# A change to a kernel

A Trainium2 kernel in raw Bass for eight cores. Each change is traced through the code before it is run; then its result is given, and at the end why.

## The inputs

From the reference program:

~~~python
kernel_name = 'mk_adaln_d1_jaxref_r8_b117b3'
~~~

The reference program's inputs, by name, type and shape, before any split over the cores:

~~~text
L0_attn_input_states: float32 [4, 512, 512]
L0_attn_in_proj_w: float32 [18560, 512]
L0_attn_conv_w: float32 [10240, 1, 4]
L0_attn_conv_b: float32 [10240]
L0_attn_dt_bias: float32 [128]
L0_attn_A_log: float32 [128]
L0_attn_D: float32 [128]
L0_attn_norm_w: float32 [8192]
L0_attn_out_w: float32 [512, 8192]
L0_ffn_W_base: float32 [512, 512]
L0_ffn_b_base: float32 [512]
L0_ffn_W_router: float32 [8, 512]
L0_ffn_lora_A: float32 [8, 16, 512]
L0_ffn_lora_B: float32 [8, 512, 16]
L0_c: float32 [4, 512]
L0_wmod: float32 [512, 3072]
~~~

## The kernel

This version passes the check below. Parts that the changes do not touch are left out, as marked.

~~~python
from contextlib import ExitStack
import concourse.bass as bass
from concourse import mybir
F32 = mybir.dt.float32
F16 = mybir.dt.float16
BF16 = mybir.dt.bfloat16
U32 = mybir.dt.uint32
ALU = mybir.AluOpType
ACT = mybir.ActivationFunctionType
AX = mybir.AxisListType
P = 128
NCORES = 8
# ... lines 13 to 16 left out
PRE = PT * P
KT = D // P
H, HP, NS, NG = 128, 64, 128, 8
HG = H // NG
HH = HG // 2
CH = HH * HP
GC = 2 * CH
XB = GC // P
NA = XB + 2
# ... lines 26 to 33 left out
NT = NG * MT
# ... lines 35 to 50 left out
NPB = 3
# ... lines 52 to 79 left out
LAST_O = step_pieces(NT - 1)
# ... lines 81 to 84 left out
def build(nc, x_in, w_in, wdt_in, conv_in, small_in, d_in, nw_in,
          wb_in, bb_in, wlr_in, lb_in, c_in, cr_in, wmod_in, out):
    with ExitStack() as ctx:
        def sb(name, shape, dt=F32):
            return ctx.enter_context(nc.sbuf_tensor(name, shape, dt))
        def sem(name):
            return ctx.enter_context(nc.semaphore(name))
# ... lines 92 to 118 left out
        yin = sb("yin", [P, 2, CH])
# ... lines 120 to 128 left out
        cdec = sb("cdec", [P, H])
        dcol = sb("dcol", [P, H])
        conv_c = sb("conv_c", [P, NG * NA * 5])
        nw64 = sb("nw64", [P, NG * XB])
        sumsq = sb("sumsq", [P, 2, 2])
        rs_tmp = sb("rs_tmp", [P, 2])
        rstd = sb("rstd", [P, 2])
        neghalf = sb("neghalf", [P, PT + MT])
        small = sb("small", [P, 4])
        mod_sb = sb("mod_sb", [P, 6 * KT])
        mod_pre = sb("mod_pre", [P, 2 * KT])
        silu_c = sb("silu_c", [P, KT])
        c_sb = sb("c_sb", [P, KT])
        one = sb("one", [1, 1])
        bn = sb("bn", [P, 6])
        mv = sb("mv", [P, PT + MT, 2])
        ve = sb("ve", [P, PT + MT])
        lnr = sb("lnr", [P, PT + MT])
        iota8 = sb("iota8", [P, NE])
        rt = sb("rt", [P, 12, NE])
        rt_i = sb("rt_i", [P, NE], U32)
        xs = xall[:, 0:2, :].rearrange("p a n -> p (a n)").rearrange("p (t n) -> p t n", t=PT + MT)
        hm_space = xall[:, 4:6, :].rearrange("p a n -> p (a n)")
        hm = [hm_space[:, i * L:(i + 1) * L] for i in range(4)]
        ones = dec[:, 0, 0:PRE]
        wdt_raw = sg[:, 0, :]
# ... lines 155 to 160 stand in the diff
        wmod_sb = [w[:].rearrange("p a n -> p (a n)").bitcast(F32).rearrange("p (k n) -> p k n", k=KT) for w in (wo_hi, wo_lo)]
        f_big = wg_hi[:, 0, :, :, :].rearrange("p h k n -> p (h k n)").bitcast(F32)
        f_big2 = wg_lo[:, 0, :, :, :].rearrange("p h k n -> p (h k n)").bitcast(F32)
        f_wb = f_big[:, 0:KT * D].rearrange("p (k n) -> p k n", k=KT)
        f_wlr = f_big2[:, 0:KT * LR].rearrange("p (k n) -> p k n", k=KT)
        f_lb = f_big2[:, KT * LR:KT * LR + D]
        f_bb = f_big2[:, KT * LR + D:KT * LR + 2 * D]
        f_ga, f_gb = z[:, 0, :], z[:, 1, :]
        f_x = [z[:, 2 + i, :] for i in range(MT)]
        f_x1 = [xall[:, i, 0:D] for i in range(MT)]
        f_xn = [xall[:, i, D:2 * D] for i in range(MT)]
        f_hT = [xall[:, 2 + i, 0:D].rearrange("p (k n) -> p k n", k=KT) for i in range(MT)]
        f_o = [xall[:, 2 + i, D:2 * D] for i in range(MT)]
        f_hw = [BT[:, i, 0:P] for i in range(MT)]
        f_hwT = [BT[:, i, P:2 * P] for i in range(MT)]
        banks = [ctx.enter_context(nc.psum_tensor(f"bank{i}", [P, 512], F32)) for i in range(8)]
        proj = banks[0:NPB]
        xbank, gbank, sbank, ybank, obank = banks[NPB:8]
        ln_bank = (proj[0], proj[1], xbank, gbank)
        c_ld, cr_ld, wdt_ld, small_ld, conv_ld, nw_ld, d_ld = (sem(n) for n in ("c_ld", "cr_ld", "wdt_ld", "small_ld", "conv_ld", "nw_ld", "d_ld"))
        x_ld = [sem(f"x_ld{t}") for t in range(PT + MT)]
        wmod_ld = [[sem(f"wmod_ld{i}{h}") for h in "ab"] for i in range(2)]
        raw_ld = [sem(f"raw_ld{i}") for i in range(NR)]
        lo_done = [sem(f"lo_done{i}") for i in range(NR)]
        dec_ld = [sem(f"dec_ld{i}") for i in range(ND)]
        const_ready, silu_step, modps_done, modc_done, pre_ready, rows_done = (
            sem(n) for n in ("const_ready", "silu_step", "modps_done", "modc_done", "pre_ready", "rows_done"))
# ... lines 188 to 195 stand in the diff
            sem(n) for n in ("hi_done", "blk_done", "blk_free", "tap0_done", "tap_done", "xc_done"))
        tx_done, tx_free, tg_done, tg_free = (sem(n) for n in ("tx_done", "tx_free", "tg_done", "tg_free"))
        is_done, is_free, state_scaled, px_done = (sem(n) for n in ("is_done", "is_free", "state_scaled", "px_done"))
        arg_done, exp_done, s_done, shi_done, slo_done = (sem(n) for n in ("arg_done", "exp_done", "s_done", "shi_done", "slo_done"))
        xdt_done, xw_done, xhi_done, xlo_done, xd_done = (sem(n) for n in ("xdt_done", "xw_done", "xhi_done", "xlo_done", "xd_done"))
        intra_done, ysum_done, yall_done, sg_done, gm_done, sq_done = (
            sem(n) for n in ("intra_done", "ysum_done", "yall_done", "sg_done", "gm_done", "sq_done"))
        rs_step, rstd_done, gn_done, ghi_done, out_done, acc_done = (
            sem(n) for n in ("rs_step", "rstd_done", "gn_done", "ghi_done", "out_done", "acc_done"))
        fw_ld, fx_ld, fg_ld, out_st = (sem(n) for n in ("fw_ld", "fx_ld", "fg_ld", "out_st"))
        fxm_done, fx1_done, fbn_done, fmv_done, fve_done, flnr_done, fxn_done, fT_done, fh_done, fbb_done = (
            sem(n) for n in ("fxm_done", "fx1_done", "fbn_done", "fmv_done", "fve_done", "flnr_done", "fxn_done", "fT_done", "fh_done", "fbb_done"))
        flr_done, frt_step, fexp_done, fhw_done, fhwT_ps, fhwT_done, fo_ps, fom_done, fo_done = (
            sem(n) for n in ("flr_done", "frt_step", "fexp_done", "fhw_done", "fhwT_ps", "fhwT_done", "fo_ps", "fom_done", "fo_done"))
        blk = ctx.enter_context(nc.Block())
        def heads(ap, n):
            return ap.unsqueeze(2).to_broadcast([P, HH, n])
        def hview(ap, n):
            return ap.rearrange("p (h n) -> p h n", n=n)
        def half(ap, h):
            return hview(ap[:, h * CH:(h + 1) * CH], HP)
        def col(T, arr, h):
            return cols[:, T % MT, T // MT, arr, h * HH:(h + 1) * HH]
        def head_cols(v, g, h):
            return v[:, g * HG + h * HH:g * HG + (h + 1) * HH]
        def conv_w(g, j, k):
            o = (g * NA + j) * 5 + k
            return conv_c[:, o:o + 1]
# ... lines 224 to 255 left out
        def piece_parts(p):
# ... lines 257 to 265 left out
            for i in range(2):
                k = 2 * p[2] + i
                res.append((wo_hi[:, k, :], wo_lo[:, k, :], r[:, i * D:(i + 1) * D], nw64[:, p[1] * XB + k:p[1] * XB + k + 1]))
            return res
        def split_lo(dve, V, p):
            i = PIDX[p]
            dve.wait_ge(hi_done, i + 1)
            parts = piece_parts(p)
            for q, (hi, lo, r, scale) in enumerate(parts):
                ins = V.scalar_tensor_tensor(lo, r, scale, hi, op0=ALU.mult, op1=ALU.subtract)
                if q == len(parts) - 1:
                    ins.then_inc(lo_done[i % NR], 1)
        def scores_rest(eng, e, T, h):
            eng.wait_ge(shi_done, 2 * T + h + 1)
            e.tensor_tensor(s_lo[:, h, :], dec_buf(T, h), s_hi[:, h, :], ALU.subtract).then_inc(slo_done, 1)
# ... lines 281 to 286 left out
        def _(sp):
            def load_piece(p):
                i = PIDX[p]
                wait_pos(sp, lo_done[i % NR], i // NR)
                sp.dma_start(raw[:, i % NR, :], w_in[i]).then_inc(raw_ld[i % NR], 16)
            def load_dec(T, h):
                if T >= NT:
                    return
                if T == 0:
                    sp.wait_ge(cum_st, 16)
                u = 2 * T + h
                wait_pos(sp, slo_done, u - ND + 1)
                src = cum_dram.rearrange("m (g f h) i -> m g f (h i)", g=NG, f=2)[T % MT, T // MT, h, :]
                sp.dma_start(dec_buf(T, h), src.partition_broadcast(P)).then_inc(dec_ld[u % ND], 16)
            def load_wmod(n):
                if n in (2, 3):
                    sp.wait_ge(modc_done, n - 1)
                if n in (4, 5):
                    sp.wait_ge(modps_done, n - 3)
                src = wmod_in[n].rearrange("p (k n) -> p k n", k=KT)
                for k in range(0, KT, KT // 2):
                    sp.dma_start(wmod_sb[n % 2][:, k:k + KT // 2, :], src[:, k:k + KT // 2, :]).then_inc(wmod_ld[n % 2][2 * k // KT], 16)
            xv = x_in.rearrange("(t p) d -> p t d", p=P)
            for t in range(PT + MT):
                sp.dma_start(xs[:, t, :], xv[:, t, :]).then_inc(x_ld[t], 16)
            def decay_consts():
                sp.wait_ge(cols_done, 3)
                sp.dma_start(cdec_dram.rearrange("(o g h) -> o g h", o=1, g=NG), cols[P - 1:P, 0, :, 2, :]).then_inc(cdec_st, 16)
                sp.wait_ge(cdec_st, 16)
                sp.dma_start(cdec[:], cdec_dram.partition_broadcast(P)).then_inc(cdec_ld, 16)
            def gate_rows(T):
                if T != 1:
                    return
                sp.wait_ge(gate_step, 8)
                sp.dma_start(gate_dram.rearrange("(o i) d -> o i d", o=1), acc[0:1, :, :]).then_inc(gate_st, 16)
            def piece(T, i):
                q = step_pieces(T)
                if T < NT - 2 and (2 if T == 0 else 0) <= i < len(q):
                    load_piece(q[i])
            def last_pieces(T):
                if T != NT - 2:
                    return
                for p in step_pieces(NT - 1):
                    load_piece(p)
            def end_loads(T):
                if T != NT - 2:
                    return
                sp.wait_ge(blk_done, gate_pos(NT - 3, 1) + 1)
                for dst, src in ((f_wb, wb_in), (f_wlr, wlr_in), (f_lb, lb_in), (f_bb, bb_in.partition_broadcast(P))):
                    sp.dma_start(dst, src).then_inc(fw_ld, 16)
                sp.wait_ge(xc_done, NBLK)
                sp.wait_ge(tx_done, x_block(NBLK - 1) + 1)
                sp.wait_ge(gate_st, 16)
                for i, dst in enumerate((f_ga, f_gb)):
                    sp.dma_start(dst, gate_dram[i].partition_broadcast(P)).then_inc(fg_ld, 16)
                for i in range(MT):
                    sp.dma_start(f_x[i], x_in[PRE + i * P:PRE + (i + 1) * P, :]).then_inc(fx_ld, 16)
# ... lines 344 to 354 stand in the diff
                load_piece(PRO_PIECES[4])
                load_wmod(5)
                load_piece(PRO_PIECES[5])
                sp.dma_start(dcol[:], d_in.partition_broadcast(P)).then_inc(d_ld, 16)
                load_piece(PRO_PIECES[6])
                load_piece(PRO_PIECES[7])
                load_piece(PRO_PIECES[8])
                load_piece(PRO_PIECES[9])
                load_piece(PRO_PIECES[10])
                load_piece(PRO_PIECES[11])
                load_dec(0, 0)
                load_piece(step_pieces(0)[0])
                load_dec(0, 1)
                load_piece(step_pieces(0)[1])
                decay_consts()
            def step(T):
                gate_rows(T)
                load_dec(T + 1, 0)
                piece(T, 0)
                piece(T, 1)
                piece(T, 2)
                load_dec(T + 1, 1)
                piece(T, 3)
                piece(T, 4)
                piece(T, 5)
                piece(T, 6)
# ... lines 381 to 389 left out
            for i in range(MT):
                sp.wait_ge(fo_done, i + 1)
                sp.dma_start(out[i * P:(i + 1) * P, :], f_o[i]).then_inc(out_st, 16)
            sp.wait_ge(out_st, 16 * MT)
        @blk.tensor
        def _(pe):
            mm, tr = nc.tensor.matmul, nc.tensor.transpose
            def three(out_ap, pairs, n_k, parts=None):
                for k in range(n_k):
# ... lines 399 to 401 left out
                    mm(out_ap, ah, bh, start=(k == 0), stop=False)
                    mm(out_ap, ah, bl, start=False, stop=False)
                    last = mm(out_ap, al, bh, start=False, stop=(k == n_k - 1))
# ... lines 405 to 426 left out
            def scores(T):
# ... lines 428 to 432 left out
                mm(xbank[:, 0:P], BT[:, g % 2, PRE + m * P:PRE + (m + 1) * P], CT[:, g % 2, m * P:(m + 1) * P], start=True, stop=True).then_inc(tx_done, 1)
# ... lines 434 to 442 left out
            def out_half(T, h):
                if T < 0:
                    return
                pe.wait_ge(tg_free, 2 * T + h + 1)
                if h == 0:
                    wait_pos(pe, acc_done, T)
                    if T == 0:
                        pe.wait_ge(rows_done, 2)
                hb = XB // 2
                for k in range(h * hb, h * hb + hb):
                    if T % MT == 0 and k % 2 == 0:
                        wait_split(pe, ("o", T // MT, k // 2))
                    mm(obank[:, :], gT_hi[:, k, :], wo_hi[:, k, :], start=(k == 0), stop=False)
                    mm(obank[:, :], gT_hi[:, k, :], wo_lo[:, k, :], start=False, stop=False)
                    r = mm(obank[:, :], gT_lo[:, k, :], wo_hi[:, k, :], start=False, stop=(k == XB - 1))
                if h == 1:
                    r.then_inc(out_done, 1)
            def out_product(T):
                out_half(T, 0)
                out_half(T, 1)
            def is_bank(key):
                wait_pos(pe, is_free, ISPOS[key])
            def inter(T, h):
# ... lines 466 to 468 left out
                mm(sbank[:, :], CT[:, g % 2, m * P:(m + 1) * P], state[:, g % 2, h * CH:(h + 1) * CH], start=True, stop=True).then_inc(is_done, 1)
            def prefix_state(g, h):
# ... lines 471 to 478 left out
                for t in range(PT):
                    r = mm(sbank[:, :], Btok[:, g % 2, t, :], pre_x(t)[:, h * CH:(h + 1) * CH], start=(t == 0), stop=(t == PT - 1))
                r.then_inc(is_done, 1)
            def tile_state(g, h):
                is_bank(("st", g, h))
                pe.wait_ge(xw_done, 2 * g + h + 1)
                mm(sbank[:, :], Btok[:, g % 2, PT, :], xw[:, h, :], start=True, stop=True).then_inc(is_done, 1)
# ... lines 486 to 520 left out
                    g_transposes(T - 1, 0)
                if m == 1:
                    g_transposes(T - 1, 0)
                gate(T, 1)
                x_transposes(s + 2 - LAG)
                if m == 0:
                    tile_state(g, 0)
                if m == 0:
                    g_transposes(T - 1, 1)
                if m == 1:
                    g_transposes(T - 1, 1)
                project(s + 3)
                intra(T, 1)
                if m == 0:
                    tile_state(g, 1)
                else:
                    prefix_state(g + 1, 0)
                project(s + 4)
                x_transposes(s + 3 - LAG)
                out_product(T - 1)
                x_transposes(s + 4 - LAG)
            def modulation(n):
                if n == 2:
                    pe.wait_ge(silu_step, 2)
                wait_pos(pe, rows_done, n - 2)
                for i in range(2):
                    pe.wait_ge(wmod_ld[n % 2][i], 16 * (n // 2 + 1))
# ... lines 548 to 553 stand in the diff
                    pe.wait_ge(xn_done, PT + MT)
                for t in range(PT + MT):
                    r = tr(ln_bank[k][:, t * P:(t + 1) * P], xs[:, t, k * P:(k + 1) * P], ident[:])
# ... lines 557 to 562 stand in the diff
                pe.wait_ge(rows_done, 2)
                for m in range(MT):
                    for a, arr in enumerate((2, 0, 3, 1)):
                        r = tr((gbank, sbank)[m][:, a * P:(a + 1) * P], hm[arr][:, PRE + m * P:PRE + (m + 1) * P], ident[:])
                    r.then_inc(dtT_done, 1)
                for t in range(PT):
# ... lines 569 to 574 stand in the diff
                modulation(2)
                project(0)
                project(1)
                modulation(3)
                project(2)
                project(3)
                project(4)
                x_transposes(0)
                x_transposes(1)
                project(5)
                x_transposes(2)
                project(6)
                x_transposes(3)
                project(7)
                x_transposes(4)
                project(8)
                dt_transposes()
                x_transposes(5)
                project(9)
                x_transposes(6)
                project(10)
                x_transposes(7)
                project(11)
                x_transposes(8)
                x_transposes(9)
                scores(0)
            lead()
            pe.wait_ge(cols_done, 3)
# ... lines 603 to 610 left out
            def ffn_router(i):
# ... lines 612 to 616 left out
                for k in range(KT):
                    pe.wait_ge(fh_done, KT * i + k + 1)
                    r = mm((sbank, ybank)[i][:, 0:LR], f_hT[i][:, k, :], f_wlr[:, k, :], start=(k == 0), stop=(k == KT - 1))
                r.then_inc(flr_done, 1)
            def ffn_base(i):
                pe.wait_ge(sg_done, 2 * NT)
                pe.wait_ge(fh_done, KT * (i + 1))
                for k in range(KT):
                    mm(proj[i][:, :], f_hT[i][:, k, :], f_wb[:, k, :], start=(k == 0), stop=False)
# ... lines 626 to 630 left out
            def ffn_lora(i):
                pe.wait_ge(fhwT_done, i + 1)
                mm(proj[i][:, :], f_hwT[i], f_lb, start=False, stop=True).then_inc(fo_ps, 1)
            def tail():
                gate(NT - 2, 0)
                inter(NT - 2, 0)
                intra(NT - 2, 0)
                prefix_state(NG - 1, 1)
                scores(NT - 1)
                inter(NT - 2, 1)
                g_transposes(NT - 3, 0)
                gate(NT - 2, 1)
                tile_state(NG - 1, 0)
                g_transposes(NT - 3, 1)
                intra(NT - 2, 1)
                tile_state(NG - 1, 1)
                out_half(NT - 3, 0)
                out_half(NT - 3, 1)
                inter(NT - 1, 0)
                gate(NT - 1, 0)
                intra(NT - 1, 0)
                inter(NT - 1, 1)
                g_transposes(NT - 2, 0)
                gate(NT - 1, 1)
                g_transposes(NT - 2, 1)
                intra(NT - 1, 1)
                out_half(NT - 2, 0)
                out_half(NT - 2, 1)
                g_transposes(NT - 1, 0)
# ... lines 660 to 667 stand in the diff
                ffn_router(1)
                ffn_base(1)
                ffn_lora(0)
                ffn_turn(1)
                ffn_lora(1)
            for T in range(NT - MT):
                step(T)
            tail()
        @blk.scalar
        def _(act):
            A = nc.scalar.activation
            def split_hi(p):
                i = PIDX[p]
                act.wait_ge(raw_ld[i % NR], 16 * (i // NR + 1))
                if p[0] == "x":
                    q = p[1] * NPAIR + p[2]
                    if q >= NXP:
                        act.wait_ge(blk_done, PPOS[("A", 2 * (q - NXP) + 1)] + 1)
                elif p[0] == "g":
                    if p[1] >= 2:
                        act.wait_ge(blk_done, gate_pos(MT * (p[1] - 2) + MT - 1, p[2]) + 1)
                else:
                    if p[1] == 0:
                        act.wait_ge(modc_done, 4)
                    wait_pos(act, out_done, MT * p[1])
                    act.wait_ge(nw_ready, 1)
# ... lines 694 to 712 left out
            def silu(n):
# ... lines 714 to 723 left out
                A(dst, z[:, n % NZ, lo:w], ACT.Silu).then_inc(xc_done, 1)
# ... lines 725 to 746 left out
            def gate_silu(T, h):
# ... lines 748 to 750 left out
                A(sg[:, h, :], proj[pos % NPB][:, :], ACT.Silu, scale=1.0 / WS).then_inc(sg_done, 1)
# ... lines 752 to 763 left out
            def decay_arg(T, h):
                if T >= NT:
                    return
                if T == 0:
                    act.wait_ge(cols_done, 3)
# ... lines 769 to 775 left out
            def decay(T, h):
                if T >= NT:
                    return
                act.wait_ge(arg_done, 2 * T + h + 1)
                A(dec_buf(T, h), dec_buf(T, h), ACT.Exp, scale=-1.0).then_inc(exp_done, 1)
            def s_head(T, h):
                if T >= NT:
                    return
                u = 2 * T + h
                act.wait_ge(s_done, u + 1)
                wait_pos(act, intra_done, u - 1)
                A(s_hi[:, h, :], dec_buf(T, h), ACT.Copy).then_inc(shi_done, 1)
# ... lines 788 to 797 left out
            def step(T):
# ... lines 799 to 811 left out
                s_head(T, 1)
                tap0(s + 1)
                silu(s)
                norm(T - 1)
                x_evac(s + 1 - LAG)
                heads_of(1)
                gate_silu(T, 0)
                tap0(s + 2)
                gT_head(T - 1, 0)
                heads_of(2)
                heads_of(3)
                x_head(T + 1, 0)
                gT_head(T - 1, 1)
                x_evac(s + 2 - LAG)
                x_evac(s + 3 - LAG)
                tap0(s + 3)
                silu(s + 1)
                gate_silu(T, 1)
                silu(s + 2)
                heads_of(4)
                heads_of(5)
                squares(T, 0)
                heads_of(6)
                tap0(s + 4)
                silu(s + 3)
                decay(T + 1, 0)
                x_evac(s + 4 - LAG)
                decay_arg(T + 1, 1)
# ... lines 840 to 847 stand in the diff
                act.wait_ge(wdt_ld, 16)
                A(dtw_hi.rearrange("p k n -> p (k n)"), wdt_raw, ACT.Copy, scale=WS).then_inc(dtw_step, 1)
            def dt_a():
                act.wait_ge(small_ld, 16)
                A(small[:, 3:4], small[:, 1:2], ACT.Exp).then_inc(dtp, 1)
            def h_full(k):
                if k == 0:
                    act.wait_ge(pre_ready, 2)
                act.wait_ge(lnT_done, k + 1)
                A(z[:, k, 0:PRE], ln_bank[k][:, 0:PRE], ACT.Identity, bias=mod_pre[:, k:k + 1], scale=mod_pre[:, KT + k:KT + k + 1]).then_inc(hf_done[k], 1)
                A(z[:, k, PRE:L], ln_bank[k][:, PRE:L], ACT.Identity, bias=mod_sb[:, k:k + 1], scale=mod_sb[:, KT + k:KT + k + 1]).then_inc(hf_done[k], 1)
            def h_high(k):
                act.wait_ge(hf_done[k], 2)
                A(hT_hi[:, k, :], z[:, k, :], ACT.Copy).then_inc(hhi_done, 1)
            def dt_bias():
                act.wait_ge(dtps_done, 1)
                A(hm[0], sbank[:, :], ACT.Identity, bias=small[:, 0:1], scale=1.0 / WS).then_inc(dtp, 1)
            def dt_exp():
                act.wait_ge(dtp, 2)
                A(hm[1], hm[0], ACT.Abs).then_inc(dtp, 1)
                act.wait_ge(dtp, 3)
                A(hm[1], hm[1], ACT.Exp, scale=-1.0).then_inc(dtp, 1)
            def dt_ln():
                act.wait_ge(dtc_done, 1)
                A(hm[2], hm[2], ACT.Ln).then_inc(dtp, 1)
                act.wait_ge(dtp, 6)
                A(hm[3], hm[2], ACT.Exp, scale=-1.0).then_inc(dtp, 1)
            def dt_decays():
                act.wait_ge(scan_done, 3)
                A(hm[3][:, PRE:L], hm[2][:, PRE:L], ACT.Exp, scale=-1.0).then_inc(dlast_done, 1)
                act.dma_start(cum_dram.rearrange("m h i -> h m i"), hm[2][:, PRE:L].rearrange("p (m i) -> p m i", m=MT)).then_inc(cum_st, 16)
                act.wait_ge(scan_done, 5)
                A(hm[1], hm[1], ACT.Exp).then_inc(dtp, 1)
                A(hm[0][:, PRE:L], hm[0][:, PRE:L], ACT.Copy, scale=XS).then_inc(dlast_done, 1)
# ... lines 882 to 890 stand in the diff
                h_full(2)
                h_high(2)
                h_high(3)
                split_hi(PRO_PIECES[0])
                split_hi(PRO_PIECES[1])
                split_hi(PRO_PIECES[2])
                dt_bias()
                dt_exp()
                tap0(0)
                copy_row(2)
                dt_ln()
                copy_row(5)
                tap0(1)
                silu(0)
                split_hi(PRO_PIECES[3])
                tap0(2)
                tap0(3)
                x_evac(0)
                silu(1)
                tap0(4)
                x_evac(1)
                split_hi(PRO_PIECES[4])
                silu(2)
                dt_decays()
                tap0(5)
                x_evac(2)
# ... lines 917 to 921 left out
                x_evac(4)
                split_hi(PRO_PIECES[5])
                tap0(7)
                silu(6)
                split_hi(PRO_PIECES[6])
                x_evac(5)
                split_hi(PRO_PIECES[7])
                tap0(8)
                tap0(9)
                split_hi(PRO_PIECES[8])
                x_evac(6)
                split_hi(PRO_PIECES[9])
                silu(7)
                silu(8)
                tap0(10)
                x_evac(7)
                x_head(0, 0)
                split_hi(PRO_PIECES[10])
                split_hi(PRO_PIECES[11])
                tap0(11)
                x_evac(8)
                silu(9)
                decay_arg(0, 0)
                x_evac(9)
                silu(10)
                decay(0, 0)
# ... lines 948 to 958 stand in the diff
            def ffn_columns(i):
                act.wait_ge(fT_done, i + 1)
                for k in range(KT):
                    A(f_hT[i][:, k, :], (xbank, gbank)[i][:, k * P:(k + 1) * P], ACT.Identity,
                      bias=mod_sb[:, 3 * KT + k:3 * KT + k + 1], scale=mod_sb[:, 4 * KT + k:4 * KT + k + 1]).then_inc(fh_done, 1)
            def ffn_exp(i):
                act.wait_ge(frt_step, 12 * i + 2)
                A(rt[:, 2, :], rt[:, 1, :], ACT.Exp, accum_out=rt[:, 3, 3:4]).then_inc(fexp_done, 1)
            def ffn_turned(i):
                act.wait_ge(fhwT_ps, i + 1)
                A(f_hwT[i], obank[:, i * P:(i + 1) * P], ACT.Copy).then_inc(fhwT_done, 1)
            def tail():
                decay_arg(NT - 1, 0)
                squares(NT - 3, 1)
                s_head(NT - 2, 1)
                norm(NT - 3)
                gate_silu(NT - 2, 0)
                x_head(NT - 2, 1)
                gT_head(NT - 3, 0)
                x_head(NT - 1, 0)
                decay_arg(NT - 1, 1)
                gate_silu(NT - 2, 1)
# ... lines 981 to 993 stand in the diff
                split_hi(LAST_O[2])
                split_hi(LAST_O[3])
                gT_head(NT - 2, 1)
                squares(NT - 1, 0)
                gate_silu(NT - 1, 1)
                squares(NT - 1, 1)
                exp_table()
                norm(NT - 1)
                gT_head(NT - 1, 0)
                gT_head(NT - 1, 1)
                ffn_columns(0)
                ffn_exp(0)
                ffn_columns(1)
                ffn_exp(1)
                ffn_turned(0)
                ffn_turned(1)
            for T in range(NT - MT):
                step(T)
            tail()
        @blk.vector
        def _(dve):
            V = nc.vector
            def tap(n, s):
                if block(n) is None:
                    return
                g, j = BLOCKS[n]
# ... lines 1020 to 1052 left out
            def y_inter(T, h):
# ... lines 1054 to 1057 left out
                V.tensor_tensor(hview(yin[:, h, :], HP), hview(sbank[:, :], HP), heads(col(T, 2, h), HP), ALU.mult).then_inc(is_free, 1)
            def prefix_state(g, h):
# ... lines 1060 to 1062 left out
                V.tensor_copy(state[:, g % 2, h * CH:(h + 1) * CH], sbank[:, :]).then_inc(is_free, 1)
            def tile_state(g, h):
# ... lines 1065 to 1067 left out
                V.tensor_tensor(st, st, sbank[:, :], ALU.add).then_inc(is_free, 1)
# ... lines 1069 to 1073 left out
            def mask_scores(T):
                if T >= NT:
                    return
                if T == 0:
                    dve.wait_ge(const_ready, 7)
# ... lines 1079 to 1099 left out
            def mod_columns(n):
                if n == 0:
                    dve.wait_ge(silu_step, 1)
                w = wmod_sb[n % 2]
                for c in range(KT):
# ... lines 1105 to 1107 left out
                    r = V.scalar_tensor_tensor(w[:, c, :], w[:, c, :], 1.0, silu_row, op0=ALU.mult, op1=ALU.mult, accum_out=mod_sb[:, k:k + 1])
# ... lines 1109 to 1150 left out
            def step(T):
# ... lines 1152 to 1154 left out
                def rest_of(i):
                    if q[i] is not None:
                        split_lo(dve, V, q[i])
# ... lines 1158 to 1202 left out
                if DVE_LAST <= T + 1 < NT:
                    scores_rest(dve, V, T + 1, 0)
# ... lines 1205 to 1208 left out
            V.memset(ones, 1.0).then_inc(const_ready, 1)
            V.memset(neghalf[:], -0.5).then_inc(const_ready, 1)
            V.memset(one[:], 1.0).then_inc(const_ready, 1)
# ... lines 1212 to 1224 left out
            def dtw_low():
                dve.wait_ge(wdt_ld, 16)
                dve.wait_ge(dtw_step, 1)
                V.scalar_tensor_tensor(dtw_lo.rearrange("p k n -> p (k n)"), wdt_raw, WS, dtw_hi.rearrange("p k n -> p (k n)"),
                                       op0=ALU.mult, op1=ALU.subtract).then_inc(dtw_step, 1)
# ... lines 1230 to 1244 left out
            def conv_scale():
                dve.wait_ge(conv_ld, 16)
                cc = conv_c[:].rearrange("p (n f) -> p n f", f=5)
                V.tensor_scalar(cc[:, :, 0:4], cc[:, :, 0:4], 1.0 / WS, None, ALU.mult).then_inc(conv_ready, 1)
            def norm_scale():
                dve.wait_ge(nw_ld, 16)
                V.tensor_scalar(nw64[:], nw64[:], WS, None, ALU.mult).then_inc(nw_ready, 1)
            def dt_log1p(i):
                if i == 0:
                    dve.wait_ge(dtp, 4)
                    V.tensor_scalar(hm[2], hm[1], 1.0, None, ALU.add).then_inc(dtp, 1)
                elif i == 1:
                    dve.wait_ge(dtp, 5)
                    V.scalar_tensor_tensor(hm[1], hm[2], -1.0, hm[1], op0=ALU.add, op1=ALU.subtract).then_inc(dtc_done, 1)
                elif i == 2:
                    dve.wait_ge(dtc_done, 1)
                    dve.wait_ge(dtp, 7)
                    V.tensor_tensor(hm[1], hm[1], hm[3], ALU.mult).then_inc(dtp, 1)
                elif i == 3:
                    dve.wait_ge(dtp, 8)
                    V.tensor_tensor(hm[1], hm[2], hm[1], ALU.subtract).then_inc(dtp, 1)
                elif i == 4:
                    dve.wait_ge(dtp, 9)
                    V.scalar_tensor_tensor(hm[0], hm[0], 0.0, hm[1], op0=ALU.max, op1=ALU.add).then_inc(dtp, 1)
                elif i == 5:
                    dve.wait_ge(dtp, 10)
                    V.tensor_scalar(hm[1], hm[0], small[:, 3:4], None, ALU.mult).then_inc(dtp, 1)
            def dt_scan():
                dve.wait_ge(dtp, 11)
                dve.wait_ge(const_ready, 3)
                for a, b in [(0, PRE)] + [(PRE + m * P, PRE + (m + 1) * P) for m in range(MT)]:
                    V.tensor_tensor_scan(hm[2][:, a:b], ones[:, 0:b - a], hm[1][:, a:b], 0.0, ALU.mult, ALU.add).then_inc(scan_done, 1)
            def dt_last():
                dve.wait_ge(scan_done, 3)
                pre_v, main_v = hm[2][:, 0:PRE], hm[2][:, PRE:L].rearrange("p (m i) -> p m i", m=MT)
                V.tensor_scalar(hm[1][:, 0:PRE], pre_v, pre_v[:, PRE - 1:PRE], None, ALU.subtract).then_inc(scan_done, 1)
                V.tensor_tensor(hm[1][:, PRE:L].rearrange("p (m i) -> p m i", m=MT), main_v, main_v[:, :, P - 1:P].to_broadcast([P, MT, P]), ALU.subtract).then_inc(scan_done, 1)
            def dt_weights():
                dve.wait_ge(dtp, 12)
                V.scalar_tensor_tensor(hm[1][:, 0:PRE], hm[1][:, 0:PRE], small[:, 2:3], hm[0][:, 0:PRE], op0=ALU.mult, op1=ALU.mult).then_inc(dlast_done, 1)
            def lay_columns():
                for m in range(MT):
                    dve.wait_ge(dtT_done, m + 1)
                    dst = cols[:, m].rearrange("p g a h -> p a g h")
                    src = (gbank, sbank)[m][:, :].rearrange("p (a g h) -> p a g h", a=4, g=NG)
                    V.tensor_scalar(dst[:, 0:1], src[:, 0:1], -1.0, None, ALU.mult)
                    V.tensor_copy(dst[:, 1:4], src[:, 1:4]).then_inc(cols_done, 1)
                dve.wait_ge(dtT_done, 3)
                V.tensor_copy(pw[:].rearrange("p t n -> p (t n)"), ybank[:, 0:PT * P]).then_inc(cols_done, 1)
            def lead():
# ... lines 1295 to 1311 left out
                split_lo(dve, V, PRO_PIECES[0])
                split_lo(dve, V, PRO_PIECES[1])
                dt_log1p(0)
                split_lo(dve, V, PRO_PIECES[2])
# ... lines 1316 to 1333 left out
                split_lo(dve, V, PRO_PIECES[3])
# ... lines 1335 to 1344 left out
                split_lo(dve, V, PRO_PIECES[4])
# ... lines 1346 to 1349 left out
                split_lo(dve, V, PRO_PIECES[5])
                lay_columns()
                split_lo(dve, V, PRO_PIECES[6])
# ... lines 1353 to 1358 left out
                split_lo(dve, V, PRO_PIECES[7])
# ... lines 1360 to 1363 left out
                split_lo(dve, V, PRO_PIECES[8])
                tap(10, 2)
                split_lo(dve, V, PRO_PIECES[9])
                tap(10, 3)
                split_lo(dve, V, PRO_PIECES[10])
                tap(11, 1)
                tap(11, 2)
                split_lo(dve, V, PRO_PIECES[11])
# ... lines 1372 to 1376 left out
            def route(i):
                lr = (sbank, ybank)[i]
                def router(n_, ins):
                    ins.then_inc(frt_step, 1)
                    dve.wait_ge(frt_step, 12 * i + n_)
                dve.wait_ge(flr_done, i + 1)
                router(1, V.max(rt[:, 0, :], lr[:, H:LR]))
                router(2, V.tensor_scalar(rt[:, 1, :], rt[:, 0, :], rt[:, 0, 0:1], None, ALU.subtract))
                router(3, V.max_index(rt_i[:], rt[:, 0, :], lr[:, H:LR]))
                router(4, V.tensor_copy(rt[:, 6, :], rt_i[:]))
                dve.wait_ge(fexp_done, i + 1)
                router(5, V.reciprocal(rt[:, 3, 0:1], rt[:, 3, 3:4]))
                router(6, V.tensor_scalar(rt[:, 5, 0:2], rt[:, 2, 0:2], rt[:, 3, 0:1], None, ALU.mult))
                router(7, V.tensor_tensor(rt[:, 3, 1:2], rt[:, 5, 0:1], rt[:, 5, 1:2], ALU.add))
                router(8, V.reciprocal(rt[:, 3, 2:3], rt[:, 3, 1:2]))
                router(9, V.tensor_scalar(rt[:, 7, 0:2], rt[:, 5, 0:2], rt[:, 3, 2:3], 2.0, ALU.mult, ALU.mult))
                router(10, V.tensor_scalar(rt[:, 8, :], iota8[:], rt[:, 6, 0:1], rt[:, 7, 0:1], ALU.is_equal, ALU.mult))
                router(11, V.tensor_scalar(rt[:, 9, :], iota8[:], rt[:, 6, 1:2], rt[:, 7, 1:2], ALU.is_equal, ALU.mult))
                router(12, V.tensor_tensor(rt[:, 10, :], rt[:, 8, :], rt[:, 9, :], ALU.add))
                V.tensor_tensor(f_hw[i].rearrange("p (e r) -> p e r", e=NE), lr[:, 0:H].rearrange("p (e r) -> p e r", e=NE),
                                rt[:, 10, :].unsqueeze(2).to_broadcast([P, NE, R]), ALU.mult).then_inc(fhw_done, 1)
            def ffn_out(i):
                dve.wait_ge(fo_ps, i + 1)
                dve.wait_ge(fbb_done, 1 + MT)
                V.tensor_tensor(f_o[i], proj[i][:, :], f_gb, ALU.mult).then_inc(fom_done, 1)
                dve.wait_ge(fom_done, i + 1)
                V.tensor_tensor(f_o[i], f_o[i], f_x1[i], ALU.add).then_inc(fo_done, 1)
            def tail():
                weigh(NT - 2, 1)
                y_inter(NT - 2, 0)
                prefix_state(NG - 1, 1)
                mask_scores(NT - 1)
                scores_rest(dve, V, NT - 2, 1)
                y_all(NT - 2, 0)
                gate_product(dve, V, NT - 2, 0)
                y_inter(NT - 2, 1)
                gT_rest(NT - 3, 0)
                tile_state(NG - 1, 0)
                gT_rest(NT - 3, 1)
                y_all(NT - 2, 1)
                tile_state(NG - 1, 1)
                gate_product(dve, V, NT - 2, 1)
                weigh(NT - 1, 0)
                scores_rest(dve, V, NT - 1, 0)
# ... lines 1421 to 1430 stand in the diff
                split_lo(dve, V, LAST_O[2])
                y_all(NT - 1, 1)
                split_lo(dve, V, LAST_O[3])
                gate_product(dve, V, NT - 1, 1)
                gT_rest(NT - 2, 1)
                mixed_so_far(0)
                mixed_so_far(1)
                mixed(0)
                gT_rest(NT - 1, 0)
# ... lines 1440 to 1449 stand in the diff
            for T in range(NT - MT):
                step(T)
            tail()
        @blk.gpsimd
        def _(pool):
            G = nc.gpsimd
            def x_dt(T, h):
                if T >= NT:
                    return
                g, m = divmod(T, MT)
                u = 2 * T + h
                if m == 0:
                    pool.wait_ge(tx_free, last_x(g, h) + 1)
                wait_pos(pool, xlo_done, u - 1)
                G.tensor_tensor(hview(xdt[:, h, :], HP), half(main_x(g, m), h), heads(col(T, 1, h), HP), ALU.mult).then_inc(xdt_done, 1)
                if m == 0:
                    if g >= 1:
                        pool.wait_ge(is_done, ISPOS[("st", g - 1, h)] + 1)
                    pool.wait_ge(xdt_done, u + 1)
                    G.tensor_tensor(hview(xw[:, h, :], HP), hview(xdt[:, h, :], HP), heads(col(T, 3, h), HP), ALU.mult).then_inc(xw_done, 1)
            def x_rest(T, h):
                if T >= NT:
                    return
                pool.wait_ge(xhi_done, 2 * T + h + 1)
                G.tensor_tensor(xdt_lo[:, h, :], xdt[:, h, :], xdt_hi[:, h, :], ALU.subtract).then_inc(xlo_done, 1)
            def prefix_x(h):
# ... lines 1476 to 1485 left out
            def y_sum(T, h):
# ... lines 1487 to 1489 left out
                G.tensor_tensor(gh, gh, yin[:, h, :], ALU.add).then_inc(ysum_done, 1)
# ... lines 1491 to 1498 left out
            def s_rest(T, h):
                if T < DVE_LAST:
                    scores_rest(pool, G, T, h)
# ... lines 1502 to 1532 left out
            G.memset(ident[:], 0.0).then_inc(const_ready, 1)
            pool.wait_ge(const_ready, 4)
            G.affine_select(out=ident[:], in_=ident[:], compare_op=ALU.not_equal, fill=1.0, base=0, pattern=[[-1, P]], channel_multiplier=1).then_inc(const_ready, 1)
            G.memset(tri[:], SS).then_inc(const_ready, 1)
            pool.wait_ge(const_ready, 6)
            G.affine_select(out=tri[:], in_=tri[:], compare_op=ALU.is_ge, fill=0.0, base=0, pattern=[[1, P]], channel_multiplier=-1).then_inc(const_ready, 1)
# ... lines 1539 to 1547 left out
            pool.wait_ge(cols_done, 3)
# ... lines 1549 to 1662 left out
~~~

## The check

Each version is built for the chip and then run in the instruction-level simulator with its race detector on. The run must end, and the outputs must be finite and agree with the reference within bounds. A version can fail by a data race, a semaphore race, a deadlock, NaN or inf, wrong values, a read of memory that it has not written, or a refusal by the build. The simulator fills memory that was never written with NaN and refuses most reads of bytes that still belong to an earlier tile.

## Change 1, to the kernel above

~~~diff
--- before.py
+++ after.py
@@ -155,6 +155,7 @@
         def mod_row(m):
             return acc[0:1, (m == 5) * 1, :]
         silu_row = yin[:, 0, :]
+        c_row = yin[0:1, 1, :]
         gate_tmp = [state[0:1, 1, i * CH:(i + 1) * CH] for i in range(2)]
         dtw_hi = s_hi[:, 0, 0:KT * H].rearrange("p (k n) -> p k n", k=KT)
         dtw_lo = s_lo[:, 0, 0:KT * H].rearrange("p (k n) -> p k n", k=KT)
@@ -188,8 +189,8 @@
         bn_done, mv_done, ve_done, lnr_done, xn_done, lnT_done, hhi_done, hlo_done = (
             sem(n) for n in ("bn_done", "mv_done", "ve_done", "lnr_done", "xn_done", "lnT_done", "hhi_done", "hlo_done"))
         hf_done = [sem(f"hf_done{k}") for k in range(KT)]
-        dtw_step, dtps_done, dtp, scan_done, dlast_done, dtT_done, cols_done, dtc_done = (
-            sem(n) for n in ("dtw_step", "dtps_done", "dtp", "scan_done", "dlast_done", "dtT_done", "cols_done", "dtc_done"))
+        crow_done, dtw_step, dtps_done, dtp, scan_done, dlast_done, dtT_done, cols_done, dtc_done = (
+            sem(n) for n in ("crow_done", "dtw_step", "dtps_done", "dtp", "scan_done", "dlast_done", "dtT_done", "cols_done", "dtc_done"))
         cum_st, cdec_st, cdec_ld, gate_st, gate_step = (sem(n) for n in ("cum_st", "cdec_st", "cdec_ld", "gate_st", "gate_step"))
         conv_ready, nw_ready = sem("conv_ready"), sem("nw_ready")
         hi_done, blk_done, blk_free, tap0_done, tap_done, xc_done = (
@@ -344,11 +345,13 @@
             def lead():
                 load_wmod(0)
                 load_wmod(1)
-                sp.dma_start(nw64[:], nw_in).then_inc(nw_ld, 16)
+                sp.dma_start(wdt_raw, wdt_in).then_inc(wdt_ld, 16)
                 load_piece(PRO_PIECES[0])
+                sp.dma_start(conv_c[:], conv_in).then_inc(conv_ld, 16)
                 load_piece(PRO_PIECES[1])
                 load_wmod(2)
                 load_piece(PRO_PIECES[2])
+                sp.dma_start(nw64[:], nw_in).then_inc(nw_ld, 16)
                 load_piece(PRO_PIECES[3])
                 load_wmod(3)
                 load_wmod(4)
@@ -548,6 +551,10 @@
                 for k in range(KT):
                     r = mm(obank[0:1, :], silu_c[:, k:k + 1], wmod_sb[n % 2][:, k, :], start=(k == 0), stop=(k == KT - 1))
                 r.then_inc(modps_done, 1)
+            def spread_c():
+                pe.wait_ge(const_ready, 5)
+                pe.wait_ge(cr_ld, 16)
+                mm(sbank[:, :], ones[0:1, 0:P], c_row, start=True, stop=True).then_inc(crow_done, 1)
             def ln_transposes(k):
                 if k == 0:
                     pe.wait_ge(const_ready, 5)
@@ -557,6 +564,7 @@
                 r.then_inc(lnT_done, 1)
             def dt_product():
                 pe.wait_ge(dtw_step, 2)
+                pe.wait_ge(silu_step, 1)
                 three(sbank[:, :], lambda k: (dtw_hi[:, k, :], dtw_lo[:, k, :], hT_hi[:, k, :], hT_lo[:, k, :]), KT, hlo_done).then_inc(dtps_done, 1)
             def dt_transposes():
                 pe.wait_ge(dlast_done, 4)
@@ -569,6 +577,7 @@
                     r = tr(ybank[:, t * P:(t + 1) * P], hm[1][:, t * P:(t + 1) * P], ident[:])
                 r.then_inc(dtT_done, 1)
             def lead():
+                spread_c()
                 for k in range(KT):
                     ln_transposes(k)
                 dt_product()
@@ -660,8 +669,8 @@
                 g_transposes(NT - 1, 1)
                 out_half(NT - 1, 0)
                 ffn_transposes(0)
+                out_half(NT - 1, 1)
                 ffn_router(0)
-                out_half(NT - 1, 1)
                 ffn_base(0)
                 ffn_transposes(1)
                 ffn_turn(0)
@@ -840,8 +849,8 @@
                 s_head(T + 1, 0)
                 decay(T + 1, 1)
             def silu_both():
-                act.wait_ge(cr_ld, 16)
-                A(silu_row, silu_row, ACT.Silu).then_inc(silu_step, 1)
+                act.wait_ge(crow_done, 1)
+                A(silu_row, sbank[:, :], ACT.Silu).then_inc(silu_step, 1)
                 act.wait_ge(c_ld, 16)
                 A(silu_c[:], c_sb[:], ACT.Silu).then_inc(silu_step, 1)
             def dtw_high():
@@ -882,9 +891,9 @@
                 act.wait_ge(dtp, 12)
                 A(hm[1][:, PRE:L], hm[1][:, PRE:L], ACT.Copy, scale=1.0 / XS).then_inc(dlast_done, 1)
             def lead():
+                silu_both()
                 dtw_high()
                 dt_a()
-                silu_both()
                 h_full(0)
                 h_high(0)
                 h_high(1)
@@ -948,11 +957,9 @@
                 decay_arg(0, 1)
                 decay(0, 1)
                 s_head(0, 0)
-            act.dma_start(silu_row, cr_in.partition_broadcast(P)).then_inc(cr_ld, 16)
+            act.dma_start(c_row, cr_in.rearrange("(o d) -> o d", o=1)).then_inc(cr_ld, 16)
             act.dma_start(c_sb[:], c_in).then_inc(c_ld, 16)
             act.dma_start(small[:, 0:3], small_in).then_inc(small_ld, 16)
-            act.dma_start(wdt_raw, wdt_in).then_inc(wdt_ld, 16)
-            act.dma_start(conv_c[:], conv_in).then_inc(conv_ld, 16)
             lead()
             def exp_table():
                 A(mod_pre[:, 0:1], neghalf[:, 0:1], ACT.Exp)
@@ -981,13 +988,13 @@
                 gT_head(NT - 3, 1)
                 squares(NT - 2, 0)
                 decay(NT - 1, 0)
+                decay(NT - 1, 1)
                 s_head(NT - 1, 0)
                 squares(NT - 2, 1)
-                decay(NT - 1, 1)
                 split_hi(LAST_O[0])
                 x_head(NT - 1, 1)
+                s_head(NT - 1, 1)
                 norm(NT - 2)
-                s_head(NT - 1, 1)
                 gate_silu(NT - 1, 0)
                 gT_head(NT - 2, 0)
                 split_hi(LAST_O[1])
@@ -1421,10 +1428,10 @@
                 accumulate(NT - 3)
                 weigh(NT - 1, 1)
                 y_inter(NT - 1, 0)
-                split_lo(dve, V, LAST_O[0])
+                scores_rest(dve, V, NT - 1, 1)
                 y_inter(NT - 1, 1)
                 y_all(NT - 1, 0)
-                scores_rest(dve, V, NT - 1, 1)
+                split_lo(dve, V, LAST_O[0])
                 gate_product(dve, V, NT - 1, 0)
                 gT_rest(NT - 2, 0)
                 split_lo(dve, V, LAST_O[1])
@@ -1440,10 +1447,10 @@
                 gT_rest(NT - 1, 1)
                 ffn_stats(0)
                 ffn_norm(0)
-                route(0)
                 mixed(1)
                 ffn_stats(1)
                 ffn_norm(1)
+                route(0)
                 route(1)
                 ffn_out(0)
                 ffn_out(1)
~~~

### Trace

1. Hunks in order.
- Setup: new view `c_row = yin[0:1, 1, :]`; new semaphore `crow_done`.
- SP lead: `wdt_raw` and `conv_c` loads are added here; `nw64` moves behind `load_wmod(2)` and `load_piece(PRO_PIECES[2])`.
- PE lead: `spread_c` writes `sbank` first; `dt_product` gains `pe.wait_ge(silu_step, 1)`.
- PE tail: `out_half(NT - 1, 1)` goes before `ffn_router(0)`.
- ACT lead: `silu_both` comes first and reads `sbank`; the row load becomes a one-partition DMA; the wdt and conv DMAs leave this queue.
- ACT tail: `decay(NT - 1, 1)` goes before `s_head(NT - 1, 0)`; `s_head(NT - 1, 1)` before `norm(NT - 2)`.
- DVE tail: `scores_rest(NT-1,1)` and `split_lo(LAST_O[0])` swap places; `route(0)` moves behind `ffn_norm(1)`.

2. Shapes of the new product. HG = 128/8 = 16, HH = 8, CH = 8*64 = 512, so `c_row` is [1, 512]. `ones[0:1, 0:P]` is [1, 128]. Contraction is 1, output [128, 512] fp32, which is exactly one 2 KiB bank. Both operands start at partition 0. The DMA source was legal as `cr_in.partition_broadcast(P)` into [P, 512], so `cr_in` is one row of 512; `rearrange("(o d) -> o d", o=1)` gives [1, 512]. The value is 1.0 * c with one term and `start=True`, so each partition gets c.

3. Are both operands written before PE reads? `c_row` is filled by the ACT-issued DMA, and `pe.wait_ge(cr_ld, 16)` needs the full increment. `ones` is the first of three DVE memsets. `const_ready` reaches 4 only with three DVE increments plus the Pool memset; Pool waits for 4 before the `affine_select` that gives 5. So value 5 includes `ones`.

4. Is `silu_row` right? ACT waits `crow_done` 1, attached to the matmul itself, then reads all of `sbank` and writes `yin[:, 0, :]`. The DMA wrote half 1, a different range. ACT reading PSUM as fp32 is legal. DVE's `mod_columns(0)` waits `silu_step` 1, incremented by that activation.

5. Can PE overwrite `sbank` while ACT reads it? Between are `ln_transposes`, whose banks are `ln_bank = (proj[0], proj[1], xbank, gbank)`, not `sbank`. `modulation` writes `obank`. The next `sbank` writer is `dt_product`, and it now has `pe.wait_ge(silu_step, 1)`. The first increment of `silu_step` is the `sbank` reader and the second is a later activation on the same strict FIFO queue, so 1 cannot come from the wrong one. `modulation(2)` still waits for 2.

6. Does a start cycle arise? ACT stops at `crow_done`; PE needs `cr_ld` and `const_ready` 5. The `cr_ld` DMA is issued on ACT before `lead()`. The memsets wait only on each other. ACT then goes to `dtw_high`, which waits on `wdt_ld` from SP, issued after `load_wmod(0)` and `load_wmod(1)`; for n = 0, 1 that helper has no wait. The wait is reachable.

7. Later reuse of the two operand regions. `ones` lies in `dec`, overwritten by `load_dec(0, 0)`, which waits `cum_st`; that store is issued in ACT `dt_decays`, behind the `crow_done` wait. The matmul read is ordered. `yin[:, 1, :]` is next written by `y_inter(0, 1)` from an `inter` product; PE completes matmuls in program order, so its `is_done` covers `spread_c`.

8. SP lead order. `conv_c` comes after piece 0, which has position 0 and thus no earlier slot to wait for. `nw64` is now behind `load_wmod(2)`, which waits `modc_done` 1. Could DVE sit in `norm_scale` at `nw_ld` before doing `mod_columns(0)`? That would close a cycle. The DVE calls of `norm_scale` and `mod_columns` are in left-out lines, so this stays open. On ACT, `nw_ready` is needed only for an "o" piece, and `silu_both` precedes all splits. No printed line shows the cycle.

9. ACT tail. `decay(NT - 1, 1)` waits `arg_done` 2NT; `decay_arg(NT - 1, 1)` is earlier in the same tail. `exp_done` order stays h = 0 then 1, so counts keep their meaning. `s_head(NT - 1, 1)` has u = 2NT - 1: it waits `s_done` 2NT and `intra_done` 2NT - 2, that is `intra(NT - 2, 1)`. DVE reaches `weigh(NT - 1, 1)` after `scores_rest(NT-1,0)` and `accumulate(NT - 3)`; PE has `out_half(NT - 3, 1)` after `intra(NT - 2, 1)`. These use `norm(NT - 3)`, already issued, not `norm(NT - 2)`. The first PE user of `norm(NT - 2)` is `g_transposes(NT - 2, 0)`, later.

10. DVE `scores_rest(NT-1,1)` now blocks `y_inter(NT - 1, 1)` until `shi_done` 2NT. ACT before that head has `split_hi(LAST_O[0])`, needing `out_done` MT*(NG-1) = NT - 2 if MT = 2, met by `out_half(NT - 3, 1)`, and `x_head(NT - 1, 1)`, fed by Pool. Pool's tail order is left out; no printed wait makes `x_dt(NT - 1, 1)` need `y_inter(NT - 1, 1)`. `slo_done` keeps its order 2NT - 1, 2NT.

11. `split_lo(LAST_O[0])` later: its first PE reader is `out_half(NT - 2, 0)` with `wait_split`. It sits after `y_all(NT - 1, 0)`, whose product `intra(NT - 1, 0)` is ahead of `out_half(NT - 2, 0)` on PE. If few raw slots made `LAST_O[1]` wait for it, ACT's `split_hi(LAST_O[1])` comes after `s_head(NT - 1, 1)`, so DVE still gets there.

12. End phase. PE: `ffn_transposes(0)`, `out_half(NT - 1, 1)`, `ffn_router(0)`. DVE: `gT_rest(NT - 1, 1)`, stats and norm 0, `mixed(1)`, stats and norm 1, `route(0)`. `mixed(1)` needs the last output half, which sits behind transposes fed by `ffn_norm(0)`: present. `route(0)` needs `flr_done` 1; `ffn_router(0)` needs `fh_done` 1..4 from `ffn_columns(0)`: present. ACT `ffn_exp(0)` waits `frt_step` 2 and gets it from `route(0)`, which depends on nothing of `ffn_columns(1)`. `ffn_transposes(1)` now gets its norm earlier. No cycle.

13. Data there: `rt` is used by `route(0)` then `route(1)` in the same order, with `frt_step` waits of 12*i + n. `f_xn[1]` is in `xall`, apart from `rt` and `BT`. `ffn_turned(0)` reads `obank` only after `ffn_turn(0)`, which needs the routed `f_hw[0]`; that now comes after `mixed(1)` has read `obank`, a stronger order. The router's own entry waits are left out, but `sbank` has no new user here.

14. Weighing. The riskiest new access is ACT's `sbank` read against `dt_product`, closed by `pe.wait_ge(silu_step, 1)`; the operand reads close by `cr_ld` and `const_ready` 5. What remains is the unseen place of `norm_scale` against the later `nw64` load, which would be a deadlock. The forecast is a pass.

Verdict before the run: it passes the check (chance of passing: 81 in 100).

### Result

The version passed the check. It also gave the right result on a Trainium2 chip.

## Why change 1 passed

A near version failed with a semaphore race:

~~~text
SemaphoreRace: PE (I-368) waits for semaphore $128 const_ready >= 1, which can be met by Pool (I-7771) (incremented it to 1) and also by DVE (I-6024) (incremented it to 2), DVE (I-6025) (incremented it to 3), DVE (I-6026) (incremented it to 4): on hardware the wait may pass after either.
~~~

From that version to this one:

~~~diff
--- before.py
+++ after.py
@@ -553,5 +553,5 @@
                 r.then_inc(modps_done, 1)
             def spread_c():
-                pe.wait_ge(const_ready, 1)
+                pe.wait_ge(const_ready, 5)
                 pe.wait_ge(cr_ld, 16)
                 mm(sbank[:, :], ones[0:1, 0:P], c_row, start=True, stop=True).then_inc(crow_done, 1)
~~~

`spread_c` is now the first call in PE's `lead()`, and its matmul takes `ones[0:1, 0:P]` as its stationary operand. DVE writes those bytes with `V.memset(ones, 1.0).then_inc(const_ready, 1)`. The same semaphore also counts two more DVE memsets and Pool's `G.memset(ident[:], 0.0)`, and nothing orders the two engines.

`pe.wait_ge(const_ready, 5)` keeps the read right. In the code the fifth count comes only from the Pool `affine_select` behind `pool.wait_ge(const_ready, 4)`. Four counts need all three DVE memsets and the Pool memset.

The near version differs only in `pe.wait_ge(const_ready, 1)`. Its message says Pool (I-7771) made the value 1 and DVE (I-6024, I-6025, I-6026) made it 2, 3 and 4, so either engine could meet the wait. Had Pool met it alone, `ones` might not have been written. The detector states that ambiguity; wrong data from it on a chip is not run.

`c_row` is covered by `pe.wait_ge(cr_ld, 16)`, the full DMA count that the skill's DMA page requires. ACT's read of `sbank` is closed against `dt_product` by `pe.wait_ge(silu_step, 1)`, whose first increment is on the reading activation itself.

The trace in hindsight. The forecast was right. Step 3 decided it: three DVE counts plus one Pool count make 4, and the gated `affine_select` makes 5. Step 5 closed the `sbank` reuse. Step 8 left `norm_scale` against the later `nw64` load open, because the DVE calls are left out; the pass shows that no deadlock arises there. Steps 9 to 13 leaned partly on unprinted bodies (`weigh`, `accumulate`, `mixed`, the router's entry waits, Pool's tail), and step 11 on an unprinted slot count; the result shows no failure in those reorderings. The chip gave the right result too. The trace found that the value 5 is safe but did not say that a value below 4 would be ambiguous between engines.

To carry over. When a new early reader waits on a semaphore that several unordered engines increment, check that the awaited count can be met by only one set of increments, and that this set holds the increment of the engine that wrote the operand.
